# Reordering the per-batch group-norm statistics chain across Pool, PE and DVE in pass 1, and the column scaling on DVE in pass 2

A Trainium2 kernel in raw Bass, reviewed for correctness before it was run.

## The reference

~~~python
import numpy as np
import jax
import jax.numpy as jnp
def _softmax(x, axis=-1):
    return jax.nn.softmax(x, axis=axis)
def _gelu(x):
    return jax.nn.gelu(x, approximate=True)
def _silu(x):
    return jax.nn.silu(x)
def _sigmoid(x):
    return jax.nn.sigmoid(x)
def _layernorm(x, axis=-1, eps=1e-5):
    m = jnp.mean(x, axis=axis, keepdims=True)
    v = jnp.var(x, axis=axis, keepdims=True)
    return (x - m) / jnp.sqrt(v + eps)
def _scatter_add(tgt, idx, src, axis=0):
    return tgt.at[idx].add(src)
def _segment_sum(src, seg, n):
    return jax.ops.segment_sum(src, seg, n)
kernel_name = 'mk_conv_preact_d1_conv_nhwc512_f4847f'
def setup_inputs(seed: int = 0):
    np.random.seed(seed)
    _w = jnp.asarray
    def _rec_inputs():
        import jax
        import jax.numpy as jnp
        _gk = jax.random.key(seed)
        x = -0.000125 + 0.9999 * jax.random.normal(jax.random.fold_in(_gk, 1), (16, 64, 64, 512), jnp.float32)
        return x
    x = _rec_inputs()
    def _L0_conv_setup():
        import jax, jax.numpy as jnp
        import numpy as np
        B, H, W, C, K = (16, 64, 64, 512, 128)
        EPS_L1 = 1e-09
        EPS_BN = 1e-05
        LEAK = 0.2
        key = jax.random.key(seed)
        ks = jax.random.split(key, 4)
        x = jax.random.normal(ks[0], (B, H, W, C), dtype=jnp.float32)
        Wq = jax.random.normal(ks[1], (C, C), dtype=jnp.float32) * (1.0 / np.sqrt(C))
        Mk = jax.random.normal(ks[2], (K, C), dtype=jnp.float32) * (1.0 / np.sqrt(C))
        Mv = jax.random.normal(ks[3], (C, K), dtype=jnp.float32) * (1.0 / np.sqrt(K))
        return {'x': x, 'Wq': Wq, 'bq': jnp.zeros((C,), jnp.float32), 'Mk': Mk, 'Mv': Mv, 'bv': jnp.zeros((C,), jnp.float32), 'gamma': jnp.ones((C,), jnp.float32), 'beta': jnp.zeros((C,), jnp.float32)}
    _L0_conv_all = _L0_conv_setup()
    _L0_conv_in = {k: v for k, v in _L0_conv_all.items() if k in ('Wq', 'bq', 'Mk', 'Mv', 'bv', 'gamma', 'beta', )}
    del _L0_conv_all
    return {
        "x": x,
        "L0_conv_Wq": _L0_conv_in["Wq"],
        "L0_conv_bq": _L0_conv_in["bq"],
        "L0_conv_Mk": _L0_conv_in["Mk"],
        "L0_conv_Mv": _L0_conv_in["Mv"],
        "L0_conv_bv": _L0_conv_in["bv"],
        "L0_conv_gamma": _L0_conv_in["gamma"],
        "L0_conv_beta": _L0_conv_in["beta"],
    }
def reference(x, L0_conv_Wq, L0_conv_bq, L0_conv_Mk, L0_conv_Mv, L0_conv_bv, L0_conv_gamma, L0_conv_beta):
    import jax
    import jax.numpy as jnp
    def _L0_conv_ref(x, Wq, bq, Mk, Mv, bv, gamma, beta):
        import jax, jax.numpy as jnp
        import numpy as np
        B, H, W, C, K = (16, 64, 64, 512, 128)
        EPS_L1 = 1e-09
        EPS_BN = 1e-05
        LEAK = 0.2
        b, h, w, c = x.shape
        idn = x
        q = jnp.einsum('bhwc,dc->bhwd', x, Wq) + bq
        qn = q.reshape(b, h * w, c)
        attn = jnp.einsum('bnc,kc->bnk', qn, Mk)
        attn = jax.nn.softmax(attn, axis=1)
        attn = attn / (EPS_L1 + attn.sum(axis=2, keepdims=True))
        out = jnp.einsum('bnk,ck->bnc', attn, Mv) + bv
        mean = out.mean(axis=(0, 1))
        var = out.var(axis=(0, 1))
        out = (out - mean) * jax.lax.rsqrt(var + EPS_BN) * gamma + beta
        out = out.reshape(b, h, w, c) + idn
        return jnp.where(out > 0, out, LEAK * out)
    def _gn(v, G=32, eps=1e-5):
        B_, H_, W_, C_ = v.shape
        g = v.reshape(B_, H_, W_, G, C_ // G)
        m = jnp.mean(g, axis=(1, 2, 4), keepdims=True)
        s = jnp.var(g, axis=(1, 2, 4), keepdims=True)
        return ((g - m) / jnp.sqrt(s + eps)).reshape(v.shape)
    def _ln_c(v, eps=1e-6):
        m = jnp.mean(v, axis=-1, keepdims=True)
        s = jnp.var(v, axis=-1, keepdims=True)
        return (v - m) / jnp.sqrt(s + eps)
    def _ln_t(v, eps=1e-5):
        m = jnp.mean(v, axis=-1, keepdims=True)
        s = jnp.var(v, axis=-1, keepdims=True)
        return (v - m) / jnp.sqrt(s + eps)
    def _to_tokens(v):
        B_, H_, W_, C_ = v.shape
        return v.reshape(B_, H_ * W_, C_)
    def _from_tokens(t, like):
        return t.reshape(like.shape)
    x = x + _L0_conv_ref(_gn(x), L0_conv_Wq, L0_conv_bq, L0_conv_Mk, L0_conv_Mv, L0_conv_bv, L0_conv_gamma, L0_conv_beta)
    return x
_drawn_inputs = setup_inputs
def setup_inputs(seed=0):
    import zlib
    import numpy as np
    out = dict(_drawn_inputs(seed))
    spreads = {'L0_conv_bq': (0.0, 0.1),
     'L0_conv_bv': (0.0, 0.1),
     'L0_conv_gamma': (1.0, 0.2),
     'L0_conv_beta': (0.0, 0.1)}
    factors = {}
    for name, (base, spread) in spreads.items():
        noise = np.random.default_rng([zlib.crc32(name.encode()), seed]).standard_normal(out[name].shape)
        drawn = base * np.exp(spread * noise) if base else spread * noise
        out[name] = jnp.asarray(drawn.astype(out[name].dtype))
    for name, factor in factors.items():
        out[name] = (out[name] * factor).astype(out[name].dtype)
    return out
~~~

## The kernel before

This version passed the check below.

Parts that the change does not touch are left out, as marked.

~~~python
from contextlib import ExitStack
import concourse.bass as bass
from concourse import mybir
P = 128
F32 = mybir.dt.float32
F32R = mybir.dt.float32r
ALU = mybir.AluOpType
ACT = mybir.ActivationFunctionType
AX = mybir.AxisListType
EPS_GN = 1e-5
EPS_L1 = 1e-9
EPS_BN = 1e-5
LEAK = 0.2
GROUPS = 32
LAG_XSPLIT = 9
LAG_LOGITS = 10
LAG_EXP = 18
LAG_PROBS = 20
LAG_TURN = 21
LAG_SPLIT = 22
LAG_SPILL = 24
LAG_GRAM = 23
ATTN_SLOTS = 3
LAG_LOAD = -1
XSPLIT = 3
POOL_SPLIT = 2
STAGE = 3
SOFT = 12
ROT = 3
DRAIN = 16
UNROLL1 = 24
UNROLL2 = 24
X_SLOTS = 12
# ... lines 34 to 36 left out
def gated_attention_kernel(nc, x, Wq, bq, Mk, Mv, bv, gamma, beta, out):
    B, H, W_, C = x.shape
    K = Mk.shape[0]
    CH = C // P
    TOK = H * W_
    ST = 4 * P
    SB = TOK // ST
    NS = B * SB
    NTOK = B * TOK
    GC = C // GROUPS
# ... lines 47 to 49 left out
    attn_dram = nc.dram_tensor("attn_spill", [NS, P, 4 * K], F32, kind="Internal").ap()
    with ExitStack() as ctx:
        def sb(name, shape, dt=F32):
            return ctx.enter_context(nc.sbuf_tensor(name, shape, dt))
        def sem(name):
            return ctx.enter_context(nc.semaphore(name))
# ... lines 56 to 60 left out
        AT = sb("AT", [P, CH, K])
# ... lines 62 to 105 left out
        with ExitStack() as first:
            def sb1(name, shape, dt=F32):
                return first.enter_context(nc.sbuf_tensor(name, shape, dt))
# ... lines 109 to 126 left out
        ps = ctx.enter_context(nc.psum_tensor("ps", [P, 8, 512], F32))
# ... lines 128 to 205 left out
        y_ready = sem("y_ready")
        def in_range(k, j, lag, unroll=UNROLL1):
            return not isinstance(k, int) or 0 <= unroll * k + j - lag < NS
        def since(k, j, lag, unroll=UNROLL1):
            n = unroll * k + j - lag
            return None if isinstance(n, int) and n < 0 else n
        def drained(k, j, lag):
            return isinstance(k, int) and NS - DRAIN <= UNROLL1 * k + j - lag < NS
        def probs_on_act(k, j):
            return (j - LAG_EXP) % SB >= 3 or drained(k, j, LAG_PROBS)
        def turn_bank(k, j):
            free = isinstance(k, int) and UNROLL1 * k + j >= NS + 2
            return ps[:, 0, :] if free and j % 2 else turn_b
# ... lines 219 to 227 left out
        def pass2(eng, step):
            whole = NS // UNROLL2
            for j in range(UNROLL2):
                step(0, j)
            with eng.Fori(1, whole) as k:
                for j in range(UNROLL2):
                    step(k, j)
            for j in range(NS - whole * UNROLL2):
                step(whole, j)
        def batch(k, j, lag):
            return ROT * k + (j - lag) // SB
        block = ctx.enter_context(nc.Block())
        @block.sync
        def _(sp):
# ... lines 242 to 250 left out
            def step(k, j):
                s = UNROLL1 * k + j
                n, q = since(k, j, LAG_LOAD), (j - LAG_LOAD) % STAGE
                if in_range(k, j, LAG_LOAD) and not (isinstance(k, int) and n < STAGE):
                    sp.wait_ge(xt_ready, 2 * (n - STAGE + 1))
                    sp.dma_start(stage[:, q, :], x_st[n]).then_inc(x_loaded[q], 16)
                if in_range(k, j, LAG_SPILL):
                    n, q = since(k, j, LAG_SPILL), (j - LAG_SPILL) % ATTN_SLOTS
                    sp.wait_ge(attn_ready, n + 1)
                    sp.dma_start(attn_dram[n], attn[:, q, :]).then_inc(attn_spilled[q], 16)
                last = s - LAG_LOGITS - 1
                if isinstance(k, int) and NS - X_SLOTS <= last < NS:
                    sp.wait_ge(logits_ready, last + 1)
                    i = last % X_SLOTS
                    sp.dma_start(ring[:, i, :], x_st[i]).then_inc(x2_loaded[i], 16)
            pass1(sp, step)
            for q, sem_q in enumerate(attn_spilled):
                sp.wait_ge(sem_q, 16 * ((NS - q + ATTN_SLOTS - 1) // ATTN_SLOTS))
            sp.dma_start(MvC[:, :, :], Mv.rearrange("(c p) k -> p c k", p=P)).then_inc(mv2_loaded, 16)
            for i in range(A2_AHEAD):
                sp.dma_start(attn2[:, i, :], attn_dram[i]).then_inc(attn2_loaded[i], 16)
            def step2(k, j):
                i = UNROLL2 * k + j
                static = isinstance(k, int)
                if not static or X_SLOTS <= i + X2_AHEAD < NS:
                    n = X2_AHEAD + j
                    q = n % X_SLOTS
                    sp.wait_ge(y_stored[q], 16 * (2 * k + n // X_SLOTS))
                    sp.dma_start(ring[:, q, :], x_st[i + X2_AHEAD]).then_inc(x2_loaded[q], 16)
                if not static or i + A2_AHEAD < NS:
                    if not static or i >= 1:
                        sp.wait_ge(attnT_ready, i)
                    q = (j + A2_AHEAD) % A2_SLOTS
# ... lines 284 to 286 left out
            pass2(sp, step2)
            for q in range(X_SLOTS):
                sp.wait_ge(y_stored[q], 16 * ((NS - q + X_SLOTS - 1) // X_SLOTS))
        @block.gpsimd
        def _(pool):
            pool.memset(ident[:, :], 0.0).then_inc(ident_zeroed, 1)
            pool.memset(gavg[:, :], 1.0 / GC).then_inc(ident_zeroed, 1)
            pool.memset(ones[:, :], 1.0).then_inc(consts_ready, 1)
            pool.memset(half_neg[:, :], -0.5).then_inc(consts_ready, 1)
            pool.wait_ge(ident_zeroed, 2)
            pool.affine_select(out=ident[:, :], in_=ident[:, :], compare_op=ALU.not_equal, fill=1.0, base=0,
                               pattern=[[-1, P]], channel_multiplier=1).then_inc(consts_ready, 1)
            gv = gavg[:, :].rearrange("p (g c) -> p g c", c=GC)
            pool.affine_select(out=gv, in_=gv, compare_op=ALU.is_ge, fill=0.0, base=0,
                               pattern=[[-GC, P // GC], [0, GC]], channel_multiplier=1).then_inc(gavg_lower, 1)
            pool.wait_ge(gavg_lower, 1)
            pool.affine_select(out=gv, in_=gv, compare_op=ALU.is_ge, fill=0.0, base=GC - 1,
                               pattern=[[GC, P // GC], [0, GC]], channel_multiplier=-1).then_inc(consts_ready, 1)
            pool.memset(attn_acc[:, :], 0.0).then_inc(acc_zeroed, 1)
            pool.wait_ge(acc_zeroed, 1)
            def step(k, j):
                if in_range(k, j, LAG_XSPLIT):
                    n, q = since(k, j, LAG_XSPLIT), (j - LAG_XSPLIT) % X_SLOTS
                    pool.wait_ge(x_hi_ready, n + 1)
                    pool.tensor_tensor(x_hl[:, q % 2, 1, 0:POOL_SPLIT, :].rearrange("p c n -> p (c n)"),
                                       ring[:, q, 0:POOL_SPLIT * ST],
                                       x_hl[:, q % 2, 0, 0:POOL_SPLIT, :].rearrange("p c n -> p (c n)"), ALU.subtract)\
                        .then_inc(x_lo_ready, 1)
                if j % SB == 1 and in_range(k, j, SB + 1):
                    pool.wait_ge(var_e_ready, batch(k, j, SB + 1) + 1)
                    pool.tensor_tensor(guess[:, :], var_e[:, :], half_neg[:, :], ALU.pow).then_inc(guess_ready, 1)
                if in_range(k, j, LAG_PROBS) and not probs_on_act(k, j):
                    pool.wait_ge(einv_ready, batch(k, j, LAG_PROBS) + 1)
                    pool.wait_ge(probs_ready, since(k, j, LAG_PROBS))
                if in_range(k, j, LAG_SPLIT):
                    n, q = since(k, j, LAG_SPLIT), (j - LAG_SPLIT) % ATTN_SLOTS
                    def add():
                        if not isinstance(k, int) or n >= 1:
                            pool.wait_ge(attn_added, n)
                        pool.tensor_tensor(attn_acc[:, :], attn_acc[:, :], attn[:, q, :], ALU.add).then_inc(attn_added, 1)
                    def split():
                        pool.wait_ge(attn_hi_ready, n + 1)
                        pool.tensor_tensor(attn_hl[:, (j - LAG_SPLIT) % 2, :, 1, :], attn[:, q, :].rearrange("p (t k) -> p t k", t=4),
                                           attn_hl[:, (j - LAG_SPLIT) % 2, :, 0, :], ALU.subtract).then_inc(attn_lo_ready, 1)
                    pool.wait_ge(attn_ready, n + 1)
                    if not drained(k, j, LAG_SPLIT):
                        add()
                        split()
                    elif j % 2:
                        add()
                    else:
                        pool.wait_ge(attn_lo_ready, n)
                        split()
                        add()
                if in_range(k, j, LAG_PROBS) and not probs_on_act(k, j):
                    q = (j - LAG_PROBS) % SOFT
                    b2 = ((j - LAG_PROBS) // SB) % ROT
                    pool.tensor_scalar(soft[:, q, :], soft[:, q, :], einv[:, b2:b2 + 1], 1.0, ALU.mult,
                                       ALU.mult).then_inc(probs_ready, 1)
            pass1(pool, step)
            pool.wait_ge(bn_sbuf, 5)
            pool.tensor_tensor(guess[:, :], var_e[:, :], half_neg[:, :], ALU.pow).then_inc(bn_guess, 1)
        @block.tensor
        def _(pe):
            pe.wait_ge(consts_ready, 4)
            def setup1():
                pe.wait_ge(mk_loaded, 16)
                for d in range(CH):
                    mm = pe.transpose(misc[:, d * P:(d + 1) * P], MkS[:, d * P:(d + 1) * P], ident[:, :])
                mm.then_inc(setup_psum, 1)
                pe.wait_ge(mv_loaded, 16)
# ... lines 358 to 362 left out
            def setup2():
                pe.wait_ge(wq_loaded, 16)
                pe.wait_ge(setup_sbuf, 3)
                for c in range(CH):
                    for d in range(CH):
                        mm = pe.matmul(misc[:, c * K:(c + 1) * K], WqS[:, d, c * P:(c + 1) * P], MkT[:, d, :],
                                       start=(d == 0), stop=(d == CH - 1))
                mm.then_inc(setup_psum, 1)
# ... lines 371 to 373 left out
            def step(k, j):
                if isinstance(k, int) and UNROLL1 * k + j == 3:
                    setup1()
                if isinstance(k, int) and UNROLL1 * k + j == 5:
                    setup2()
                if isinstance(k, int) and UNROLL1 * k + j == 7:
                    pe.wait_ge(setup_sbuf, 5)
                s = since(k, j, 0)
                if in_range(k, j, 0):
                    pe.wait_ge(x_loaded[j % STAGE], 16 * (UNROLL1 // STAGE * k + j // STAGE + 1))
                    for h in range(2):
                        if not isinstance(k, int) or s >= 1:
# ... lines 386 to 390 left out
                        mm.then_inc(xt_ready, 1)
                if j % SB == 2 and in_range(k, j, SB + 2):
                    pe.wait_ge(shift_ready, batch(k, j, SB + 2) + 1)
                    par = ((j - SB - 2) // SB) % ROT
                    for c in range(CH):
                        mm = pe.matmul(misc[:, 16:17], AT[:, c, :], shift_cur[:, par, c:c + 1], start=(c == 0), stop=(c == CH - 1))
                    mm.then_inc(lshift_ready, 1)
                if in_range(k, j, LAG_LOGITS):
                    n, q = since(k, j, LAG_LOGITS), (j - LAG_LOGITS) % X_SLOTS
                    par = ((j - LAG_LOGITS) // SB) % ROT
                    if (j - LAG_LOGITS) % SB == 0:
                        pe.wait_ge(weights_ready, batch(k, j, LAG_LOGITS) + 1)
                    if not isinstance(k, int) or n >= 1:
                        pe.wait_ge(logits_copied, n)
                    for c in range(XSPLIT, CH):
                        pe.matmul(logit_b, ATs[:, par, c - XSPLIT, :], ring[:, q, c * ST:(c + 1) * ST],
                                  start=(c == XSPLIT), stop=False, skip_group_check=True)
                    for c in range(XSPLIT):
                        if c == 0:
                            pe.wait_ge(x_lo_ready, n + 1)
                        if c == POOL_SPLIT:
                            pe.wait_ge(x_lo2_ready, n + 1)
                        for w, v in ((0, 0), (0, 1), (1, 0)):
                            mm = pe.matmul(logit_b, A_hl[:, par, w, c, :], x_hl[:, q % 2, v, c, :], start=False,
                                           stop=(c == XSPLIT - 1 and w == 1), skip_group_check=True)
                    mm.then_inc(logits_ready, 1)
                if j % SB == 1 and in_range(k, j, SB + 1):
                    pe.wait_ge(spread_ready, batch(k, j, SB + 1) + 1)
                    pe.matmul(misc[:, 8:8 + CH], gavg[:, :], spread[:, :], start=True, stop=True).then_inc(gvar_ready, 1)
                if in_range(k, j, LAG_TURN):
                    n, q = since(k, j, LAG_TURN), (j - LAG_TURN) % SOFT
                    pe.wait_ge(probs_ready, n + 1)
                    if isinstance(k, int) and s == NS + 3:
                        pe.wait_ge(xt_copied, 2 * NS)
                    elif isinstance(k, int) and s > NS + 3:
                        pe.wait_ge(attn_ready, n - 1)
                    elif not isinstance(k, int) or n >= 1:
                        pe.wait_ge(attn_ready, n)
                    for t in range(4):
                        mm = pe.transpose(turn_bank(k, j)[:, t * P:(t + 1) * P], soft[:, q, t * P:(t + 1) * P], ident[:, :])
                    mm.then_inc(turned, 1)
                if in_range(k, j, LAG_GRAM):
                    n, q = since(k, j, LAG_GRAM), (j - LAG_GRAM) % 2
                    pe.wait_ge(attn_lo_ready, n + 1)
                    for t in range(4):
                        mm = pe.matmul(gram_b, attn_hl[:, q, t, 0, :], attn_hl[:, q, t, :, :],
                                       start=(isinstance(k, int) and n == 0 and t == 0),
                                       stop=(isinstance(k, int) and n == NS - 1 and t == 3), skip_group_check=True)
                    mm.then_inc(gram_done, 1)
                if j % SB == 0 and in_range(k, j, SB):
                    pe.wait_ge(chan_ready, batch(k, j, SB) + 1)
                    pe.matmul(misc[:, 0:CH], gavg[:, :], chan[:, :, 0], start=True, stop=True).then_inc(gmean_ready, 1)
            pass1(pe, step)
            pe.wait_ge(attn_added, NS)
            for t in range(4):
                pe.matmul(misc[0:1, 0:K], ones[:, 0:1], attn_acc[:, t * K:(t + 1) * K], start=(t == 0), stop=(t == 3))
            for t in range(4):
                mm = pe.matmul(misc[:, K:K + 1], attn_acc[:, t * K:(t + 1) * K], ones[:, 0:1], start=(t == 0), stop=(t == 3))
            mm.then_inc(bn_psum, 1)
            pe.wait_ge(gram_parts, 1)
            pe.transpose(turn_b[:, 0:K], gram_hl, ident[:, :]).then_inc(gram_turned, 1)
            pe.wait_ge(bn_sbuf, 2)
            pe.matmul(misc[:, 2 * K:3 * K], mrow[:, :], mrow[:, :], start=True, stop=True).then_inc(bn_psum, 1)
            pe.wait_ge(bn_sbuf, 3)
            pe.matmul(turn_b, cov, MvT[:, :], start=True, stop=True).then_inc(bn_psum, 1)
            pe.wait_ge(bn_sbuf, 4)
            for c in range(CH):
                pe.matmul(misc[:, 3 * K + c:3 * K + c + 1], prod[:, c * P:(c + 1) * P], ones[:, 0:1], start=True, stop=True)
            for c in range(CH):
                mm = pe.matmul(misc[:, 3 * K + 8 + c:3 * K + 9 + c], MvT[:, c * P:(c + 1) * P], mcol[:, :], start=True, stop=True)
            mm.then_inc(bn_psum, 1)
            def weights(b):
# ... lines 463 to 466 left out
            def turn_attn(k, j):
                i = UNROLL2 * k + j
                pe.wait_ge(attn2_loaded[j % A2_SLOTS], 16 * (3 * k + j // A2_SLOTS + 1))
                if j % SB == 5 and (not isinstance(k, int) or i - 2 + SB < NS):
                    pe.wait_ge(Wout_lo_ready, 3 * k + j // SB + 2)
                elif not isinstance(i, int) or i >= 1:
# ... lines 473 to 489 left out
            def step2(k, j):
                i = UNROLL2 * k + j
                static = isinstance(k, int)
                if not static or i + 1 < NS:
                    turn_attn(k, j + 1)
                pe.wait_ge(x2_loaded[j % X_SLOTS], 16 * (2 * k + j // X_SLOTS + 1))
# ... lines 496 to 522 left out
        def _(act):
            def step(k, j):
# ... lines 525 to 547 left out
                if in_range(k, j, LAG_SPLIT):
                    n, q = since(k, j, LAG_SPLIT), (j - LAG_SPLIT) % ATTN_SLOTS
                    act.wait_ge(attn_ready, n + 1)
                    if not isinstance(k, int) or n >= 2:
                        act.wait_ge(gram_done, n - 1)
                    act.activation(attn_hl[:, (j - LAG_SPLIT) % 2, :, 0, :], attn[:, q, :].rearrange("p (t k) -> p t k", t=4),
                                   ACT.Copy).then_inc(attn_hi_ready, 1)
                if in_range(k, j, LAG_PROBS) and probs_on_act(k, j):
                    n, q = since(k, j, LAG_PROBS), (j - LAG_PROBS) % SOFT
                    b2 = ((j - LAG_PROBS) // SB) % ROT
                    act.wait_ge(einv_ready, batch(k, j, LAG_PROBS) + 1)
                    if not isinstance(k, int) or n >= 1:
                        act.wait_ge(probs_ready, n)
# ... lines 561 to 590 left out
        def _(dve):
            dve.wait_ge(consts_ready, 4)
            def setup1():
                dve.wait_ge(setup_psum, 1)
                dve.tensor_copy(ring[:, 11, 2 * C:3 * C], misc).then_inc(setup_sbuf, 1)
                dve.wait_ge(setup_psum, 2)
                dve.tensor_copy(MvT[:, :], logit_b).then_inc(setup_sbuf, 1)
                dve.wait_ge(setup_psum, 3)
                dve.tensor_copy(vcol[:, :, :].rearrange("p v c -> p (v c)"), turn_b[:, 0:16]).then_inc(setup_sbuf, 1)
            def setup2():
                dve.wait_ge(setup_psum, 4)
                dve.tensor_copy(AT[:, :, :].rearrange("p c k -> p (c k)"), misc).then_inc(setup_sbuf, 1)
                dve.wait_ge(setup_psum, 5)
                dve.tensor_copy(bias0[:, :], turn_b[:, 16:17]).then_inc(setup_sbuf, 1)
                dve.wait_ge(setup_sbuf, 5)
            def newton(n, done):
                dve.tensor_tensor(nw1[:, :], guess[:, :], guess[:, :], ALU.mult).then_inc(nw1_ready, 1)
                dve.wait_ge(nw1_ready, n)
                dve.tensor_tensor(nw2[:, :], nw1[:, :], var_e[:, :], ALU.mult).then_inc(nw2_ready, 1)
                dve.wait_ge(nw2_ready, n)
                dve.tensor_scalar(nw3[:, :], nw2[:, :], -0.5, 1.5, ALU.mult, ALU.add).then_inc(nw3_ready, 1)
                dve.wait_ge(nw3_ready, n)
                dve.tensor_tensor(done, guess[:, :], nw3[:, :], ALU.mult).then_inc(rstd_ready, 1)
                dve.wait_ge(rstd_ready, n)
            def step(k, j):
                static = isinstance(k, int)
                if static and UNROLL1 * k + j == 4:
                    setup1()
                if static and UNROLL1 * k + j == 6:
                    setup2()
                s = since(k, j, 0)
                complete = j % SB == 0 and in_range(k, j, SB)
                if complete:
                    dve.wait_ge(stats_ready, s)
                def aggregate():
# ... lines 626 to 628 left out
                    ins.then_inc(chan_ready, 1)
                if in_range(k, j, LAG_XSPLIT):
                    n, q = since(k, j, LAG_XSPLIT), (j - LAG_XSPLIT) % X_SLOTS
                    dve.wait_ge(x_hi_ready, n + 1)
                    dve.tensor_tensor(x_hl[:, q % 2, 1, POOL_SPLIT:XSPLIT, :].rearrange("p c n -> p (c n)"),
                                      ring[:, q, POOL_SPLIT * ST:XSPLIT * ST],
                                      x_hl[:, q % 2, 0, POOL_SPLIT:XSPLIT, :].rearrange("p c n -> p (c n)"),
                                      ALU.subtract).then_inc(x_lo2_ready, 1)
                if in_range(k, j, 0):
                    for h in range(2):
                        dve.wait_ge(xt_copied, 2 * s + h + 1)
# ... lines 640 to 644 left out
                elif complete:
                    aggregate()
                if j % SB == 1 and in_range(k, j, SB + 1):
                    dve.wait_ge(gvar_ready, batch(k, j, SB + 1) + 1)
                    dve.tensor_scalar(var_e[:, :], misc[:, 8:8 + CH], EPS_GN, None, ALU.add).then_inc(var_e_ready, 1)
                if j % SB == 2 and in_range(k, j, SB + 2):
                    b1, par1 = batch(k, j, SB + 2), ((j - SB - 2) // SB) % ROT
                    dve.wait_ge(lshift_ready, b1 + 1)
                    dve.tensor_tensor(lbias[:, par1:par1 + 1], bias0[:, :], misc[:, 16:17], ALU.subtract)\
                       .then_inc(lbias_ready, 1)
                if (j - LAG_PROBS) % SB == 0 and in_range(k, j, LAG_PROBS):
                    bp, parp = batch(k, j, LAG_PROBS), ((j - LAG_PROBS) // SB) % ROT
                    dve.wait_ge(exp_ready, SB * (bp + 1))
                    dve.tensor_reduce(esum1[:, parp:parp + 1], esum[:, parp, :], AX.X, ALU.add).then_inc(esum_ready, 1)
                    dve.wait_ge(esum_ready, bp + 1)
                    dve.reciprocal(einv[:, parp:parp + 1], esum1[:, parp:parp + 1]).then_inc(einv_ready, 1)
                if in_range(k, j, LAG_LOGITS):
                    n, q = since(k, j, LAG_LOGITS), (j - LAG_LOGITS) % SOFT
                    g, parl = (j - LAG_LOGITS) % SB, ((j - LAG_LOGITS) // SB) % ROT
                    bl = batch(k, j, LAG_LOGITS)
                    dve.wait_ge(lbias_ready, bl + 1)
                    dve.wait_ge(logits_ready, n + 1)
                    if not static or n >= SOFT:
                        dve.wait_ge(turned, n - SOFT + 1)
                    dve.tensor_scalar(soft[:, q, :], logit_b, lbias[:, parl:parl + 1], None, ALU.add, ALU.max,
                                      accum_out=smax[:, parl, g:g + 1]).then_inc(logits_copied, 1)
                    if g == SB - 1:
                        dve.wait_ge(logits_copied, n + 1)
                        dve.tensor_reduce(nmax[:, parl:parl + 1], smax[:, parl, :], AX.X, ALU.max, negate=True)\
                           .then_inc(nmax_ready, 1)
                if in_range(k, j, LAG_TURN):
                    n, q = since(k, j, LAG_TURN), (j - LAG_TURN) % ATTN_SLOTS
                    tb = turn_bank(k, j).rearrange("p (t k) -> p t k", t=4)
                    dve.wait_ge(turned, n + 1)
                    dve.tensor_reduce(tsum[:, :], tb, AX.X, ALU.add).then_inc(tsum_ready, 1)
                    dve.wait_ge(tsum_ready, n + 1)
                    dve.tensor_scalar(tsum_e[:, :], tsum[:, :], EPS_L1, None, ALU.add).then_inc(tsum_e_ready, 1)
                    dve.wait_ge(tsum_e_ready, n + 1)
                    dve.reciprocal(tinv[:, :], tsum_e[:, :]).then_inc(tinv_ready, 1)
                    dve.wait_ge(tinv_ready, n + 1)
                    if not static or n >= ATTN_SLOTS:
                        dve.wait_ge(attn_spilled[q], 16 * (UNROLL1 // ATTN_SLOTS * k + (j - LAG_TURN) // ATTN_SLOTS))
                        dve.wait_ge(attn_added, n - ATTN_SLOTS + 1)
                        dve.wait_ge(attn_lo_ready, n - ATTN_SLOTS + 1)
                    dve.tensor_tensor(attn[:, q, :].rearrange("p (t k) -> p t k", t=4), tb,
                                      tinv[:, :].unsqueeze(2).to_broadcast([P, 4, K]), ALU.mult).then_inc(attn_ready, 1)
                if j % SB == 1 and in_range(k, j, SB + 1):
                    b, par = batch(k, j, SB + 1), ((j - SB - 1) // SB) % ROT
                    dve.wait_ge(var_e_ready, b + 1)
                    dve.wait_ge(guess_ready, b + 1)
                    newton(b + 1, rstd_cur[:, par, :])
                    dve.tensor_tensor(shift_cur[:, par, :], misc[:, 0:CH], rstd_cur[:, par, :], ALU.mult)\
                       .then_inc(shift_ready, 1)
                    dve.tensor_tensor(A_split[:, :, :], AT[:, 0:XSPLIT, :],
                                      rstd_cur[:, par, 0:XSPLIT].unsqueeze(2).to_broadcast([P, XSPLIT, K]),
                                      ALU.mult).then_inc(weights_scaled, 1)
                    dve.tensor_tensor(ATs[:, par, :, :], AT[:, XSPLIT:CH, :],
                                      rstd_cur[:, par, XSPLIT:CH].unsqueeze(2).to_broadcast([P, CH - XSPLIT, K]),
                                      ALU.mult)
                    dve.wait_ge(weights_scaled, b + 1)
                    dve.tensor_copy(A_hl[:, par, 0, :, :], A_split[:, :, :]).then_inc(weights_hi, 1)
                    dve.wait_ge(weights_hi, b + 1)
                    dve.tensor_tensor(A_hl[:, par, 1, :, :], A_split[:, :, :], A_hl[:, par, 0, :, :],
                                      ALU.subtract).then_inc(weights_ready, 1)
                    dve.wait_ge(shift_ready, b + 1)
                    dve.tensor_copy(rstd[:, bass.ds(b, 1), :], rstd_cur[:, par:par + 1, :])
                    dve.tensor_tensor(gstd[:, bass.ds(b, 1), :], var_e[:, :].unsqueeze(1), rstd_cur[:, par:par + 1, :],
                                      ALU.mult)
                    dve.tensor_copy(shift[:, bass.ds(b, 1), :], shift_cur[:, par:par + 1, :]).then_inc(cols_kept, 1)
                if complete:
                    b = batch(k, j, SB)
                    dve.wait_ge(gmean_ready, b + 1)
                    dve.tensor_tensor(dev[:, :], chan[:, :, 0], misc[:, 0:CH], ALU.subtract).then_inc(dev_ready, 1)
                    dve.wait_ge(dev_ready, b + 1)
                    dve.tensor_tensor(dev2[:, :], dev[:, :], dev[:, :], ALU.mult).then_inc(dev2_ready, 1)
                    dve.wait_ge(dev2_ready, b + 1)
                    dve.tensor_tensor(spread[:, :], dev2[:, :], chan[:, :, 1], ALU.add).then_inc(spread_ready, 1)
                if drained(k, j, LAG_SPLIT) and j % 2:
                    n, q = since(k, j, LAG_SPLIT), (j - LAG_SPLIT) % ATTN_SLOTS
                    dve.wait_ge(attn_lo_ready, n)
                    dve.wait_ge(attn_hi_ready, n + 1)
                    dve.tensor_tensor(attn_hl[:, (j - LAG_SPLIT) % 2, :, 1, :], attn[:, q, :].rearrange("p (t k) -> p t k", t=4),
                                      attn_hl[:, (j - LAG_SPLIT) % 2, :, 0, :], ALU.subtract).then_inc(attn_lo_ready, 1)
            pass1(dve, step)
            dve.wait_ge(gram_done, NS)
            dve.tensor_scalar(gram_hl, gram_b[:, K:2 * K], 1.0 / NTOK, None, ALU.mult).then_inc(gram_parts, 1)
            dve.tensor_scalar(gram_hh, gram_b[:, 0:K], 1.0 / NTOK, None, ALU.mult).then_inc(gram_parts, 1)
            dve.wait_ge(gram_parts, 2)
            dve.tensor_tensor(gram_half, gram_hh, gram_hl, ALU.add).then_inc(gram_parts, 1)
            dve.wait_ge(gram_parts, 3)
            dve.wait_ge(gram_turned, 1)
            dve.tensor_tensor(gram, gram_half, turn_b[:, 0:K], ALU.add).then_inc(gram_parts, 1)
            dve.wait_ge(gram_parts, 4)
            dve.wait_ge(bn_psum, 1)
            dve.tensor_scalar(mrow[:, :], misc[0:1, 0:K], 1.0 / NTOK, None, ALU.mult).then_inc(bn_sbuf, 1)
            dve.tensor_scalar(mcol[:, :], misc[:, K:K + 1], 1.0 / NTOK, None, ALU.mult).then_inc(bn_sbuf, 1)
            dve.wait_ge(bn_sbuf, 2)
            dve.wait_ge(bn_psum, 2)
            dve.tensor_tensor(cov, gram, misc[:, 2 * K:3 * K], ALU.subtract).then_inc(bn_sbuf, 1)
            dve.wait_ge(bn_psum, 3)
            dve.tensor_tensor(prod, turn_b, MvT[:, :], ALU.mult).then_inc(bn_sbuf, 1)
            dve.wait_ge(bn_psum, 4)
            dve.tensor_scalar(var_e[:, :], misc[:, 3 * K:3 * K + CH], EPS_BN, None, ALU.add).then_inc(bn_sbuf, 1)
            dve.tensor_tensor(omean[:, :], misc[:, 3 * K + 8:3 * K + 8 + CH], vcol[:, 1, :], ALU.add).then_inc(bn_self, 1)
            dve.wait_ge(bn_sbuf, 5)
            dve.wait_ge(bn_guess, 1)
            newton(B + 1, bn_m[:, :])
            dve.tensor_tensor(bn_s[:, :], bn_m[:, :], vcol[:, 2, :], ALU.mult).then_inc(bn_sbuf, 1)
            dve.wait_ge(bn_sbuf, 6)
            dve.wait_ge(bn_self, 1)
            dve.tensor_tensor(bn_d[:, :], vcol[:, 1, :], omean[:, :], ALU.subtract).then_inc(bn_self, 1)
            dve.wait_ge(bn_self, 2)
            dve.tensor_tensor(dev[:, :], bn_d[:, :], bn_s[:, :], ALU.mult).then_inc(bn_self, 1)
            dve.wait_ge(bn_self, 3)
            dve.tensor_tensor(bn_t[:, :], dev[:, :], vcol[:, 3, :], ALU.add).then_inc(bn_self, 1)
            dve.wait_ge(bn_self, 4)
            dve.wait_ge(cols_kept, B)
            dve.tensor_tensor(Tcol[:, :, :], bn_t[:, :].unsqueeze(1).to_broadcast([P, B, CH]), shift[:, :, :],
                              ALU.subtract).then_inc(bn_self, 1)
            dve.tensor_tensor(coef[:, :, :], bn_s[:, :].unsqueeze(1).to_broadcast([P, B, CH]), gstd[:, :, :],
                              ALU.mult).then_inc(bn_self, 1)
            dve.wait_ge(bn_self, 6)
            def columns(b, b3):
                dve.tensor_copy(cur[:, b3, 0:1, :], rstd[:, bass.ds(b, 1), :])
                dve.tensor_copy(cur[:, b3, 1:2, :], Tcol[:, bass.ds(b, 1), :])
# ... lines 770 to 772 left out
                if not isinstance(b, int) or b >= 1:
                    dve.wait_ge(Wout_psum, b)
                dve.tensor_tensor(MvS[:, :, :], MvC[:, :, :], cur[:, b3, 2, :].unsqueeze(2).to_broadcast([P, CH, K]),
                                  ALU.mult).then_inc(MvS_ready, 1)
            def split_weights(b, b3):
                dve.wait_ge(Wout_hi_ready, b + 1)
                dve.tensor_tensor(Wout_lo[:, b3, :], turn2_b, Wout_hi[:, b3, :], ALU.subtract).then_inc(Wout_lo_ready, 1)
            def split_attn(k, j):
                dve.wait_ge(attnT_hi_ready, UNROLL2 * k + j + 1)
                dve.tensor_tensor(attnT_lo[:, j % 2, :], turn2_b, attnT_hi[:, j % 2, :], ALU.subtract)\
                   .then_inc(attnT_lo_ready, 1)
            columns(0, 0)
            split_weights(0, 0)
            split_attn(0, 0)
            def finish(k, j, h):
                xh = ring[:, j % X_SLOTS, 2 * h * C:2 * (h + 1) * C].rearrange("p (t c) -> p t c", t=2)
                dve.wait_ge(turned_back, 2 * (UNROLL2 * k + j) + h + 1)
                dve.tensor_tensor(xh, back_b[:, 2 * h:2 * h + 2, :], xh, ALU.add).then_inc(y_ready, 1)
            def step2(k, j):
                i = UNROLL2 * k + j
                static = isinstance(k, int)
                if not static or i + 1 < NS:
                    split_attn(k, j + 1)
                for h in range(2):
                    z = zs[:, j % 2, 2 * h:2 * h + 2, :]
                    dve.wait_ge(z_ready, 4 * i + 2 * h + 2)
                    dve.scalar_tensor_tensor(out=z, in0=z, scalar=LEAK, in1=z, op0=ALU.mult, op1=ALU.max)\
                       .then_inc(leaky_done, 1)
                    if not static or i >= 1:
                        finish(k, j - 1, h)
                    if h == 0 and j % SB == 3 and (not static or i + SB < NS):
                        split_weights(3 * k + j // SB + 1, (j // SB + 1) % 3)
                if j % SB == 2 and (not static or i + SB < NS):
                    columns(3 * k + j // SB + 1, (j // SB + 1) % 3)
            pass2(dve, step2)
            last = NS - 1
            for h in range(2):
                finish(last // UNROLL2, last % UNROLL2, h)
_INS = ["x", "L0_conv_Wq", "L0_conv_bq", "L0_conv_Mk", "L0_conv_Mv", "L0_conv_bv", "L0_conv_gamma", "L0_conv_beta"]
def kernel(**inputs):
    import numpy as _np
    import concourse.bacc as _bacc
    from concourse import mybir as _mybir
    from concourse.bass_utils import run_bass_kernel_spmd as _run
    nc = _bacc.Bacc("TRN2", target_bir_lowering=False, num_devices=1)
    arrays, args = {}, []
    for name in _INS:
        a = _np.ascontiguousarray(inputs[name])
        arrays[f"in_{name}_dram"] = a
        args.append(nc.dram_tensor(f"in_{name}_dram", a.shape, _mybir.dt.from_np(a.dtype), kind="ExternalInput").ap())
    shape = inputs["x"].shape
    args.append(nc.dram_tensor("out_0_dram", shape, _mybir.dt.float32, kind="ExternalOutput").ap())
    gated_attention_kernel(nc, *args)
    r = _run(nc, [arrays], core_ids=[0])
    return r.results[0]["out_0_dram"]
~~~

## The change

The change shortens the per-batch critical path from the group variance to the scaled weights. Pool computes the `pow` guess before its x split. PE issues the small `gavg` by `spread` matmul among the logit matmuls instead of after them, and DVE runs the Newton step and weight scaling before the attention normalisation. In pass 2, DVE prepares the next batch's columns before the leaky step rather than after it, so PE can start the next output weights earlier.

~~~diff
--- before.py
+++ after.py
@@ -304,18 +304,18 @@
                                pattern=[[GC, P // GC], [0, GC]], channel_multiplier=-1).then_inc(consts_ready, 1)
             pool.memset(attn_acc[:, :], 0.0).then_inc(acc_zeroed, 1)
             pool.wait_ge(acc_zeroed, 1)
             def step(k, j):
+                if j % SB == 1 and in_range(k, j, SB + 1):
+                    pool.wait_ge(var_e_ready, batch(k, j, SB + 1) + 1)
+                    pool.tensor_tensor(guess[:, :], var_e[:, :], half_neg[:, :], ALU.pow).then_inc(guess_ready, 1)
                 if in_range(k, j, LAG_XSPLIT):
                     n, q = since(k, j, LAG_XSPLIT), (j - LAG_XSPLIT) % X_SLOTS
                     pool.wait_ge(x_hi_ready, n + 1)
                     pool.tensor_tensor(x_hl[:, q % 2, 1, 0:POOL_SPLIT, :].rearrange("p c n -> p (c n)"),
                                        ring[:, q, 0:POOL_SPLIT * ST],
                                        x_hl[:, q % 2, 0, 0:POOL_SPLIT, :].rearrange("p c n -> p (c n)"), ALU.subtract)\
                         .then_inc(x_lo_ready, 1)
-                if j % SB == 1 and in_range(k, j, SB + 1):
-                    pool.wait_ge(var_e_ready, batch(k, j, SB + 1) + 1)
-                    pool.tensor_tensor(guess[:, :], var_e[:, :], half_neg[:, :], ALU.pow).then_inc(guess_ready, 1)
                 if in_range(k, j, LAG_PROBS) and not probs_on_act(k, j):
                     pool.wait_ge(einv_ready, batch(k, j, LAG_PROBS) + 1)
                     pool.wait_ge(probs_ready, since(k, j, LAG_PROBS))
                 if in_range(k, j, LAG_SPLIT):
@@ -409,15 +409,15 @@
                         if c == 0:
                             pe.wait_ge(x_lo_ready, n + 1)
                         if c == POOL_SPLIT:
                             pe.wait_ge(x_lo2_ready, n + 1)
+                        if j % SB == 1 and in_range(k, j, SB + 1):
+                            pe.wait_ge(spread_ready, batch(k, j, SB + 1) + 1)
+                            pe.matmul(misc[:, 8:8 + CH], gavg[:, :], spread[:, :], start=True, stop=True).then_inc(gvar_ready, 1)
                         for w, v in ((0, 0), (0, 1), (1, 0)):
                             mm = pe.matmul(logit_b, A_hl[:, par, w, c, :], x_hl[:, q % 2, v, c, :], start=False,
                                            stop=(c == XSPLIT - 1 and w == 1), skip_group_check=True)
                     mm.then_inc(logits_ready, 1)
-                if j % SB == 1 and in_range(k, j, SB + 1):
-                    pe.wait_ge(spread_ready, batch(k, j, SB + 1) + 1)
-                    pe.matmul(misc[:, 8:8 + CH], gavg[:, :], spread[:, :], start=True, stop=True).then_inc(gvar_ready, 1)
                 if in_range(k, j, LAG_TURN):
                     n, q = since(k, j, LAG_TURN), (j - LAG_TURN) % SOFT
                     pe.wait_ge(probs_ready, n + 1)
                     if isinstance(k, int) and s == NS + 3:
@@ -671,24 +671,8 @@
                     if g == SB - 1:
                         dve.wait_ge(logits_copied, n + 1)
                         dve.tensor_reduce(nmax[:, parl:parl + 1], smax[:, parl, :], AX.X, ALU.max, negate=True)\
                            .then_inc(nmax_ready, 1)
-                if in_range(k, j, LAG_TURN):
-                    n, q = since(k, j, LAG_TURN), (j - LAG_TURN) % ATTN_SLOTS
-                    tb = turn_bank(k, j).rearrange("p (t k) -> p t k", t=4)
-                    dve.wait_ge(turned, n + 1)
-                    dve.tensor_reduce(tsum[:, :], tb, AX.X, ALU.add).then_inc(tsum_ready, 1)
-                    dve.wait_ge(tsum_ready, n + 1)
-                    dve.tensor_scalar(tsum_e[:, :], tsum[:, :], EPS_L1, None, ALU.add).then_inc(tsum_e_ready, 1)
-                    dve.wait_ge(tsum_e_ready, n + 1)
-                    dve.reciprocal(tinv[:, :], tsum_e[:, :]).then_inc(tinv_ready, 1)
-                    dve.wait_ge(tinv_ready, n + 1)
-                    if not static or n >= ATTN_SLOTS:
-                        dve.wait_ge(attn_spilled[q], 16 * (UNROLL1 // ATTN_SLOTS * k + (j - LAG_TURN) // ATTN_SLOTS))
-                        dve.wait_ge(attn_added, n - ATTN_SLOTS + 1)
-                        dve.wait_ge(attn_lo_ready, n - ATTN_SLOTS + 1)
-                    dve.tensor_tensor(attn[:, q, :].rearrange("p (t k) -> p t k", t=4), tb,
-                                      tinv[:, :].unsqueeze(2).to_broadcast([P, 4, K]), ALU.mult).then_inc(attn_ready, 1)
                 if j % SB == 1 and in_range(k, j, SB + 1):
                     b, par = batch(k, j, SB + 1), ((j - SB - 1) // SB) % ROT
                     dve.wait_ge(var_e_ready, b + 1)
                     dve.wait_ge(guess_ready, b + 1)
@@ -710,8 +694,24 @@
                     dve.tensor_copy(rstd[:, bass.ds(b, 1), :], rstd_cur[:, par:par + 1, :])
                     dve.tensor_tensor(gstd[:, bass.ds(b, 1), :], var_e[:, :].unsqueeze(1), rstd_cur[:, par:par + 1, :],
                                       ALU.mult)
                     dve.tensor_copy(shift[:, bass.ds(b, 1), :], shift_cur[:, par:par + 1, :]).then_inc(cols_kept, 1)
+                if in_range(k, j, LAG_TURN):
+                    n, q = since(k, j, LAG_TURN), (j - LAG_TURN) % ATTN_SLOTS
+                    tb = turn_bank(k, j).rearrange("p (t k) -> p t k", t=4)
+                    dve.wait_ge(turned, n + 1)
+                    dve.tensor_reduce(tsum[:, :], tb, AX.X, ALU.add).then_inc(tsum_ready, 1)
+                    dve.wait_ge(tsum_ready, n + 1)
+                    dve.tensor_scalar(tsum_e[:, :], tsum[:, :], EPS_L1, None, ALU.add).then_inc(tsum_e_ready, 1)
+                    dve.wait_ge(tsum_e_ready, n + 1)
+                    dve.reciprocal(tinv[:, :], tsum_e[:, :]).then_inc(tinv_ready, 1)
+                    dve.wait_ge(tinv_ready, n + 1)
+                    if not static or n >= ATTN_SLOTS:
+                        dve.wait_ge(attn_spilled[q], 16 * (UNROLL1 // ATTN_SLOTS * k + (j - LAG_TURN) // ATTN_SLOTS))
+                        dve.wait_ge(attn_added, n - ATTN_SLOTS + 1)
+                        dve.wait_ge(attn_lo_ready, n - ATTN_SLOTS + 1)
+                    dve.tensor_tensor(attn[:, q, :].rearrange("p (t k) -> p t k", t=4), tb,
+                                      tinv[:, :].unsqueeze(2).to_broadcast([P, 4, K]), ALU.mult).then_inc(attn_ready, 1)
                 if complete:
                     b = batch(k, j, SB)
                     dve.wait_ge(gmean_ready, b + 1)
                     dve.tensor_tensor(dev[:, :], chan[:, :, 0], misc[:, 0:CH], ALU.subtract).then_inc(dev_ready, 1)
@@ -792,8 +792,10 @@
                 i = UNROLL2 * k + j
                 static = isinstance(k, int)
                 if not static or i + 1 < NS:
                     split_attn(k, j + 1)
+                if j % SB == 2 and (not static or i + SB < NS):
+                    columns(3 * k + j // SB + 1, (j // SB + 1) % 3)
                 for h in range(2):
                     z = zs[:, j % 2, 2 * h:2 * h + 2, :]
                     dve.wait_ge(z_ready, 4 * i + 2 * h + 2)
                     dve.scalar_tensor_tensor(out=z, in0=z, scalar=LEAK, in1=z, op0=ALU.mult, op1=ALU.max)\
@@ -801,10 +803,8 @@
                     if not static or i >= 1:
                         finish(k, j - 1, h)
                     if h == 0 and j % SB == 3 and (not static or i + SB < NS):
                         split_weights(3 * k + j // SB + 1, (j // SB + 1) % 3)
-                if j % SB == 2 and (not static or i + SB < NS):
-                    columns(3 * k + j // SB + 1, (j // SB + 1) % 3)
             pass2(dve, step2)
             last = NS - 1
             for h in range(2):
                 finish(last // UNROLL2, last % UNROLL2, h)
~~~

## The check

The check is the build for the chip, then a run in the instruction-level simulator with its race detector on. The run must end, and the outputs must be finite and agree with the reference within bounds. The ways it can end:

A. it passes
B. a data race: two accesses to the same memory (SBUF, PSUM or DRAM) that nothing orders, a PSUM bank conflict among them
C. a semaphore race: a wait that different increments can meet, or an increment or clear that is not ordered with a wait and can change what the wait sees
D. deadlock or hang: instructions wait on each other for ever, whether the build finds the cycle, the simulator stops, or the run times out
E. NaN or inf turns up in an output or on the way
F. wrong values: finite, but they differ from the reference by more than the check allows
G. a read of memory that was never written or still holds another tile's data, or an access out of bounds
H. the build refuses the kernel: no space, an operand or instruction that the hardware rules do not allow, or a check of the builder such as low-precision accumulation
I. the chip stops the program with an error

## The review, before the run

Sizes: SB = 8, NS = 128, UNROLL1 = 24, and batch b's variance step is s = 8b + 9.

**gvar_ready, PE to DVE (least trust).** The matmul into `misc[:, 8:8 + CH]` was a step-level statement guarded by `j % SB == 1 and in_range(k, j, SB + 1)`. It now also sits inside `if in_range(k, j, LAG_LOGITS):` and inside `for c in range(XSPLIT):`. Both enclosures change how often it is issued.

- Batch 0: SB + 1 = 9 but LAG_LOGITS = 10. The `k == 0` steps are static, as `setup1` at step 3 requires. At j = 9, `in_range(0, 9, 9)` gives 0, which is true. `in_range(0, 9, 10)` gives -1, which is false. The logits block is skipped, so batch 0's matmul is never issued.
- DVE at step 9 still executes `dve.wait_ge(gvar_ready, batch(k, j, SB + 1) + 1)`, which is `gvar_ready >= 1`. Nothing increments it at or before this step.
- PE moves to step 10. There `j % SB == 2 and in_range(k, j, SB + 2)` holds, and it waits on `shift_ready >= 1`. DVE increments `shift_ready` only after `newton`, behind the wait it is stuck in. The next candidate increment is PE step 17, which PE cannot reach.
- Pool at step 9 sits on `var_e_ready >= 1`, which DVE also produces behind the same wait. The cycle is closed: PE waits for DVE, and DVE waits for PE.
- Later batches would be wrong as well. XSPLIT = 3, so each issues the matmul three times and raises `gvar_ready` by 3. DVE's wait passes before the third, and it would read `misc[:, 8:8 + CH]` while the third rewrites it. Batch 1 would leave the count at 3, so batch 2's wait for 3 would already be met. That is a data race and a stale variance, but execution stops before step 17.

**Could anything fail earlier?** Steps 0 to 8 contain no reordered instruction that is active. The first is Pool's `guess` at step 9, which waits on `var_e_ready`. The added matmul has legal operands, with its own `start=True, stop=True`. The logit group beside it uses `skip_group_check=True`. No build refusal is visible.

**Pool order.** `guess` before the x split is safe by itself. PE's logits at step s need `x_lo_ready >= s - 9`, which Pool reaches at step s - 1. No cycle arises from this move.

**DVE turn block after Newton.** Pool's `guess` at step s needs Pool's step s - 1 finished. That needs `attn_ready` up to tile s - 23, written by DVE at step s - 2. PE's turn at step s needs tile s - 22, written at DVE step s - 1. The waits on `attn_spilled`, `attn_added` and `attn_lo_ready` travel with the block. Safe.

**misc columns.** The mean uses 0:CH, the variance 8:12 and the shift column 16. The columns are disjoint, and each use is ordered by its own semaphore in the original placement.

**Pass 2 `columns`.** It still waits on `Wout_psum` before writing `MvS`. The `cur` slot rotates over three batches, so the slot being replaced belongs to a batch two back, whose z work is finished by then. Moving it ahead of the `z_ready` waits of the same step looks safe. Some of PE's `weights` lines are not shown.

**Numerics and uninitialised reads.** Arithmetic and layouts are unchanged. No early read is reached, because DVE blocks before it reads the variance columns.

Chances: A 1%, B 3%, C 2%, D 92%, E 0%, F 1%, G 0%, H 1%, I 0%.
Forecast: D

## The result

The version deadlocked.

~~~text
DeadlockException: Deadlock detected!
simulate(): machine quiescent with 57 timeline(s) still parked — deadlock:
  core 0 I-10695: parked on SemWait { wait: SyncWait { sync_type: semaphore, id: 120, ant_name: Some("gvar_ready"), wait_mode: sem_ge_imm, wait_value: Some(1), wait_reg: None }, receive_overhead_ns: 7 }
  core 0 I-10697: parked on DeviceAcquire { device: Engine { engine: DVE, component: WAIT_STAGE }, role: OTHER, parts: DeviceParts { mask: 65535, mode: 0 } }
  core 0 I-1388: parked on SemWait { wait: SyncWait { sync_type: semaphore, id: 121, ant_name: Some("var_e_ready"), wait_mode: sem_ge_imm, wait_value: Some(1), wait_reg: None }, receive_overhead_ns: 35 }
  core 0 I-1390: parked on DeviceAcquire { device: Engine { engine: Pool, component: WAIT_STAGE }, role: OTHER, parts: DeviceParts { mask: 65535, mode: 0 } }
  core 0 I-1392: parked on DeviceAcquire { device: Engine { engine: Pool, component: WAIT_STAGE }, role: OTHER, parts: DeviceParts { mask: 65535, mode: 0 } }
  core 0 I-1394: parked on DeviceAcquire { device: Engine { engine: Pool, component: WAIT_STAGE }, role: OTHER, parts: DeviceParts { mask: 65535, mode: 0 } }
  core 0 I-1396: parked on DeviceAcquire { device: Engine { engine: Pool, component: WAIT_STAGE }, role: OTHER, parts: DeviceParts { mask: 65535, mode: 0 } }
  core 0 I-1398: parked on DeviceAcquire { device: Engine { engine: Pool, component: WAIT_STAGE }, role: OTHER, parts: DeviceParts { mask: 65535, mode: 0 } }
  core 0 I-1400: parked on DeviceAcquire { device: Engine { engine: Pool, component: WAIT_STAGE }, role: OTHER, parts: DeviceParts { mask: 65535, mode: 0 } }
  core 0 I-1402: parked on DeviceAcquire { device: Engine { engine: Pool, component: WAIT_STAGE }, role: OTHER, parts: DeviceParts { mask: 65535, mode: 0 } }
  core 0 I-1404: parked on DeviceAcquire { device: Engine { engine: Pool, component: WAIT_STAGE }, role: OTHER, parts: DeviceParts { mask: 65535, mode: 0 } }
  core 0 I-1412: parked on DeviceAcquire { device: Engine { engine: Pool, component: ISSUE_QUEUE }, role: OTHER, parts: DeviceParts { mask: 65535, mode: 0 } }
  core 0 I-2172: parked on DeviceAcquire { device: Engine { engine: PE, component: WAIT_STAGE }, role: OTHER, parts: DeviceParts { mask: 65535, mode: 0 } }
  core 0 I-2172: parked on SemWait { wait: SyncWait { sync_type: semaphore, id: 127, ant_name: Some("shift_ready"), wait_mode: sem_ge_imm, wait_value: Some(1), wait_reg: None }, receive_overhead_ns: 29 }
  core 0 I-2173: parked on DeviceAcquire { device: Engine { engin
~~~

## The repair

A later version passed the same check. Against the failing version:

~~~diff
--- before.py
+++ after.py
@@ -389,40 +389,44 @@
                                 mm = pe.transpose(xtb[:, c, t * P:(t + 1) * P], xs[:, j % STAGE, t, c * P:(c + 1) * P],
                                                   ident[:, :])
                         mm.then_inc(xt_ready, 1)
                 if j % SB == 2 and in_range(k, j, SB + 2):
                     pe.wait_ge(shift_ready, batch(k, j, SB + 2) + 1)
                     par = ((j - SB - 2) // SB) % ROT
                     for c in range(CH):
                         mm = pe.matmul(misc[:, 16:17], AT[:, c, :], shift_cur[:, par, c:c + 1], start=(c == 0), stop=(c == CH - 1))
                     mm.then_inc(lshift_ready, 1)
+                def group_variances():
+                    if j % SB == 1 and in_range(k, j, SB + 1):
+                        pe.wait_ge(spread_ready, batch(k, j, SB + 1) + 1)
+                        pe.matmul(misc[:, 8:8 + CH], gavg[:, :], spread[:, :], start=True, stop=True).then_inc(gvar_ready, 1)
                 if in_range(k, j, LAG_LOGITS):
                     n, q = since(k, j, LAG_LOGITS), (j - LAG_LOGITS) % X_SLOTS
                     par = ((j - LAG_LOGITS) // SB) % ROT
                     if (j - LAG_LOGITS) % SB == 0:
                         pe.wait_ge(weights_ready, batch(k, j, LAG_LOGITS) + 1)
                     if not isinstance(k, int) or n >= 1:
                         pe.wait_ge(logits_copied, n)
                     for c in range(XSPLIT, CH):
                         pe.matmul(logit_b, ATs[:, par, c - XSPLIT, :], ring[:, q, c * ST:(c + 1) * ST],
                                   start=(c == XSPLIT), stop=False, skip_group_check=True)
                     for c in range(XSPLIT):
                         if c == 0:
                             pe.wait_ge(x_lo_ready, n + 1)
                         if c == POOL_SPLIT:
                             pe.wait_ge(x_lo2_ready, n + 1)
-                        if j % SB == 1 and in_range(k, j, SB + 1):
-                            pe.wait_ge(spread_ready, batch(k, j, SB + 1) + 1)
-                            pe.matmul(misc[:, 8:8 + CH], gavg[:, :], spread[:, :], start=True, stop=True).then_inc(gvar_ready, 1)
+                            group_variances()
                         for w, v in ((0, 0), (0, 1), (1, 0)):
                             mm = pe.matmul(logit_b, A_hl[:, par, w, c, :], x_hl[:, q % 2, v, c, :], start=False,
                                            stop=(c == XSPLIT - 1 and w == 1), skip_group_check=True)
                     mm.then_inc(logits_ready, 1)
+                else:
+                    group_variances()
                 if in_range(k, j, LAG_TURN):
                     n, q = since(k, j, LAG_TURN), (j - LAG_TURN) % SOFT
                     pe.wait_ge(probs_ready, n + 1)
                     if isinstance(k, int) and s == NS + 3:
                         pe.wait_ge(xt_copied, 2 * NS)
                     elif isinstance(k, int) and s > NS + 3:
                         pe.wait_ge(attn_ready, n - 1)
                     elif not isinstance(k, int) or n >= 1:
                         pe.wait_ge(attn_ready, n)
~~~

## Which parts matter

Each of these was run through the same check:

- only the part of the repair at lines 398 to 398 (from `if in_range(k, j, LAG_LOGITS):`) of the failing version: deadlocked, as before
- the repair without its part at lines 413 to 415 (from `if j % SB == 1 and in_range(k, j, SB + 1):`) of the failing version: failed with a data race ("PsumBankConflict: PSUM bank conflict (core 0): DVE READ(ps) and the earlier PE WRITE(ps) both use PSUM bank 7, partitions 0-31, and nothing orders them: the earlier instruction is PE instruction #404 and engine DVE is only synchronized with PE instructions through #396. Two engines may not access one 2048-byte PSUM bank within the same 32-partition quadrant at the same time, reads included and whether or not their bytes overlap (here partitions 0-127 on PE and 0-127 on DVE): the bank is one single-ported RAM per partition and the hardware does not arbitr")
- the repair without its part at lines 420 to 420 (from `if in_range(k, j, LAG_TURN):`) of the failing version: deadlocked, as before

## Why

The fault is the new place of the group-variance matmul on PE. The lines

`if j % SB == 1 and in_range(k, j, SB + 1):`
`pe.matmul(misc[:, 8:8 + CH], gavg[:, :], spread[:, :], start=True, stop=True).then_inc(gvar_ready, 1)`

now sit inside `if in_range(k, j, LAG_LOGITS):` and inside `for c in range(XSPLIT):`. The first enclosure drops the matmul for batch 0. The second issues it three times for every later batch.

**The deadlock.** Batch 0's variance step is s = SB + 1 = 9. Here `in_range(k, j, SB + 1)` sees 9 - 9 = 0 and holds. `in_range(k, j, LAG_LOGITS)` sees 9 - 10 = -1 and fails, so PE skips the block and the matmul with it.

1. DVE at step 9 reaches `dve.wait_ge(gvar_ready, batch(k, j, SB + 1) + 1)`, that is `gvar_ready` >= 1, and parks. This is the first parked wait in the message.
2. Pool at step 9 now starts with `pool.wait_ge(var_e_ready, ...)`, that is >= 1. DVE raises `var_e_ready` in the instruction after its parked wait, so Pool parks too.
3. PE goes on to step 10 and `pe.wait_ge(shift_ready, batch(k, j, SB + 2) + 1)`, again >= 1. DVE raises `shift_ready` after `newton`, later in the same step 9, so PE parks. The only remaining increments of `gvar_ready` lie at PE step 17 and after.

All three waits appear in the tool text with value 1.

**The hidden second fault.** Batch 1's step is 17, where the logits block runs, and XSPLIT = 3 gives three writes and three increments. The run without the change at lines 413 to 415 kept the `else:` call and the triple issue. It got past step 9 and failed with a PSUM bank conflict in bank 7, with DVE synchronised with PE only through #396 and the PE write being #404. That fits a DVE wait met by the first of the three matmuls: four matmuls per `c` trip put the third one eight later. The line that places `misc` in a bank is left out and the message names no columns, so which DVE read it was is not settled.

**The repair.** It has three parts.

- `def group_variances():` alone issues nothing, and that part alone still deadlocked.
- `else:` with `group_variances()` restores batch 0's matmul at step 9. Without it the repair still deadlocked. No other step needs it: the last variance step is 8·15 + 9 = 129, where the logits block is active.
- In the loop, the call is indented under `if c == POOL_SPLIT:`, so it runs once per step, at c = 2. Without that change the bank conflict appeared.

The last two parts are both needed, and the definition is what they call. Together they restore one matmul and one increment per batch. This cures the fault and does not merely silence the check.

The repair leaves the earlier `guess` on Pool, the DVE turn block after Newton and the earlier `columns` in pass 2 as they were. The passing version contains all of them, so they are not the fault. In this deadlock Pool's new order changes where Pool parks, not whether it parks.

## On a chip

By the code, a chip would hang as well: no engine can raise `gvar_ready` before DVE passes its wait, and the Trainium skill's page on debugging hangs names unsatisfiable semaphore waits as a cause of kernel hangs. If only the missing batch were restored, the triple issue could do harm too, since the skill's PSUM page says that a TensorE write meeting a VectorE read in one bank and quadrant raises `PSUM_COLLISION` and mostly gives the reader wrong data.

## The review in hindsight

The review was right, in letter and in cause. The deciding step was to evaluate both guards at one number: at j = 9, "`in_range(0, 9, 9)` gives 0, which is true. `in_range(0, 9, 10)` gives -1, which is false." It then placed each waiter in code order: DVE on `gvar_ready`, Pool on `var_e_ready`, PE on `shift_ready` at step 10. The tool parked the three on exactly these semaphores, each with value 1.

It also saw that XSPLIT = 3 issues the matmul three times and called the result a data race. The run that kept the triple issue confirmed this with a bank conflict.

One argument is incomplete, though that did no harm. Under "misc columns" the review offers disjoint columns as part of the safety case. The conflict rule goes by bank and quadrant "whether or not their bytes overlap", as the tool text says, so disjoint columns, which keep the values apart, do not by themselves prevent a conflict: the semaphores must order the uses in the new placement too, and the review states their order for the original placement.

## What to carry to other kernels

When an instruction moves into a block guarded by another lag, evaluate both guards at the first and last step where the old guard holds. Here lags of 9 and 10 differ by one step, and that step lost batch 0's only increment.
When it moves into a loop, count its increments over all trips against the waits: an extra issue can let a wait pass while later copies still write the bank.
A deadlock can hide a second fault from the same move, so check the move for both missing and repeated issues.
